# Reordering the state update, the two statistics aggregations and the residual add inside the attention stage's VectorE step

A Trainium2 kernel in raw Bass, reviewed for correctness before it was run.

## The reference

~~~python
import numpy as np
import jax
import jax.numpy as jnp
def _softmax(x, axis=-1):
    return jax.nn.softmax(x, axis=axis)
def _gelu(x):
    return jax.nn.gelu(x, approximate=True)
def _silu(x):
    return jax.nn.silu(x)
def _sigmoid(x):
    return jax.nn.sigmoid(x)
def _layernorm(x, axis=-1, eps=1e-05):
    m = jnp.mean(x, axis=axis, keepdims=True)
    v = jnp.var(x, axis=axis, keepdims=True)
    return (x - m) / jnp.sqrt(v + eps)
def _scatter_add(tgt, idx, src, axis=0):
    return tgt.at[idx].add(src)
def _segment_sum(src, seg, n):
    return jax.ops.segment_sum(src, seg, n)
kernel_name = 'mk_macaron_d1_jaxref_r4_aebc8a'
def setup_inputs(seed: int=0):
    np.random.seed(seed)
    _w = jnp.asarray
    def _L0_attn_setup():
        import jax, jax.numpy as jnp
        import numpy as np
        NUM_HEADS = 16
        LN_EPS = 1e-05
        FEAT_EPS = 0.0001
        key = jax.random.key(seed)
        ks = jax.random.split(key, 4)
        B, L, D = (2, 512, 256)
        scale = 0.02
        return {'x': jax.random.normal(ks[0], (B, L, D), dtype=jnp.float32), 'Wqkv': jax.random.normal(ks[1], (3 * D, D), dtype=jnp.float32) * scale, 'bqkv': jnp.zeros((3 * D,), dtype=jnp.float32), 'Wout': jax.random.normal(ks[2], (D, D), dtype=jnp.float32) * scale, 'bout': jnp.zeros((D,), dtype=jnp.float32), 'gamma': jnp.ones((D,), dtype=jnp.float32), 'beta': jnp.zeros((D,), dtype=jnp.float32)}
    _L0_attn_in = _L0_attn_setup()
    def _L0_ffn_setup():
        import jax, jax.numpy as jnp
        import numpy as np
        BLOCK = 16
        _GRID = jnp.array([0.0, 0.5, 1.0, 1.5, 2.0, 3.0, 4.0, 6.0], dtype=jnp.float32)
        _MID = jnp.array([0.25, 0.75, 1.25, 1.75, 2.5, 3.5, 5.0], dtype=jnp.float32)
        def fp4_quant_dequant(x):
            shape = x.shape
            xb = x.reshape(shape[:-1] + (shape[-1] // BLOCK, BLOCK))
            scale = jnp.max(jnp.abs(xb), axis=-1, keepdims=True) / 6.0
            scale = jnp.maximum(scale, jnp.float32(1e-12))
            xn = xb / scale
            idx = jnp.searchsorted(_MID, jnp.abs(xn))
            q = _GRID[idx] * jnp.sign(xn) * scale
            return q.reshape(shape)
        def fp4_linear(x, w):
            xq = fp4_quant_dequant(x)
            wq = fp4_quant_dequant(w)
            return jnp.einsum('bsk,nk->bsn', xq, wq)
        key = jax.random.key(seed)
        k1, k2, k3, k4 = jax.random.split(key, 4)
        H, I = (256, 704)
        x = jax.random.normal(k1, (4, 1024, H), dtype=jnp.float32)
        w_gate = jax.random.normal(k2, (I, H), dtype=jnp.float32) * 0.02
        w_up = jax.random.normal(k3, (I, H), dtype=jnp.float32) * 0.02
        w_down = jax.random.normal(k4, (H, I), dtype=jnp.float32) * 0.02
        return {'x': x, 'w_gate': w_gate, 'w_up': w_up, 'w_down': w_down}
    _L0_ffn_in = _L0_ffn_setup()
    _d = {'L0_attn_x': _L0_attn_in['x'], 'L0_attn_Wqkv': _L0_attn_in['Wqkv'], 'L0_attn_bqkv': _L0_attn_in['bqkv'], 'L0_attn_Wout': _L0_attn_in['Wout'], 'L0_attn_bout': _L0_attn_in['bout'], 'L0_attn_gamma': _L0_attn_in['gamma'], 'L0_attn_beta': _L0_attn_in['beta'], 'L0_ffn_w_gate': _L0_ffn_in['w_gate'], 'L0_ffn_w_up': _L0_ffn_in['w_up'], 'L0_ffn_w_down': _L0_ffn_in['w_down']}
    _x0 = _d['L0_attn_x']
    _d['L0_attn_x'] = jax.random.normal(jax.random.fold_in(jax.random.key(seed), 1), (16, 1024, 256), dtype=_x0.dtype)
    del _x0
    return _d
def reference(L0_attn_x, L0_attn_Wqkv, L0_attn_bqkv, L0_attn_Wout, L0_attn_bout, L0_attn_gamma, L0_attn_beta, L0_ffn_w_gate, L0_ffn_w_up, L0_ffn_w_down):
    def _L0_attn_ref(x, Wqkv, bqkv, Wout, bout, gamma, beta):
        import jax, jax.numpy as jnp
        import numpy as np
        NUM_HEADS = 16
        LN_EPS = 1e-05
        FEAT_EPS = 0.0001
        B, L, D = x.shape
        H = NUM_HEADS
        E = D // H
        qkv = x @ Wqkv.T + bqkv
        q, k, v = jnp.split(qkv, 3, axis=-1)
        q = q.reshape(B, L, H, E)
        k = k.reshape(B, L, H, E)
        v = v.reshape(B, L, H, E)
        q = (jax.nn.elu(q) + 1.0 + FEAT_EPS) / jnp.sqrt(jnp.asarray(E, q.dtype))
        k = jax.nn.elu(k) + 1.0 + FEAT_EPS
        kv = jnp.einsum('blhe,blhf->blhef', k, v)
        kv_cumsum = jnp.cumsum(kv, axis=1)
        k_cumsum = jnp.cumsum(k, axis=1)
        num = jnp.einsum('blhe,blhef->blhf', q, kv_cumsum)
        den = jnp.einsum('blhe,blhe->blh', q, k_cumsum)[..., None] + FEAT_EPS
        out = (num / den).reshape(B, L, D)
        out = out @ Wout.T + bout
        mu = jnp.mean(out, axis=-1, keepdims=True)
        var = jnp.var(out, axis=-1, keepdims=True)
        return (out - mu) / jnp.sqrt(var + LN_EPS) * gamma + beta
    def _L0_ffn_ref(x, w_gate, w_up, w_down):
        import jax, jax.numpy as jnp
        import numpy as np
        BLOCK = 16
        _GRID = jnp.array([0.0, 0.5, 1.0, 1.5, 2.0, 3.0, 4.0, 6.0], dtype=jnp.float32)
        _MID = jnp.array([0.25, 0.75, 1.25, 1.75, 2.5, 3.5, 5.0], dtype=jnp.float32)
        def fp4_quant_dequant(x):
            shape = x.shape
            xb = x.reshape(shape[:-1] + (shape[-1] // BLOCK, BLOCK))
            scale = jnp.max(jnp.abs(xb), axis=-1, keepdims=True) / 6.0
            scale = jnp.maximum(scale, jnp.float32(1e-12))
            xn = xb / scale
            idx = jnp.searchsorted(_MID, jnp.abs(xn))
            q = _GRID[idx] * jnp.sign(xn) * scale
            return q.reshape(shape)
        def fp4_linear(x, w):
            xq = fp4_quant_dequant(x)
            wq = fp4_quant_dequant(w)
            return jnp.einsum('bsk,nk->bsn', xq, wq)
        gate = fp4_linear(x, w_gate)
        y = fp4_linear(x, w_up)
        h = jax.nn.silu(gate) * y
        return fp4_linear(h, w_down)
    x = L0_attn_x
    x = x + 0.5 * _L0_ffn_ref(_layernorm(x, axis=-1), L0_ffn_w_gate, L0_ffn_w_up, L0_ffn_w_down)
    x = x + _L0_attn_ref(_layernorm(x, axis=-1), L0_attn_Wqkv, L0_attn_bqkv, L0_attn_Wout, L0_attn_bout, L0_attn_gamma, L0_attn_beta)
    x = x + 0.5 * _L0_ffn_ref(_layernorm(x, axis=-1), L0_ffn_w_gate, L0_ffn_w_up, L0_ffn_w_down)
    return x
_drawn_inputs = setup_inputs
def setup_inputs(seed=0):
    import zlib
    import numpy as np
    out = dict(_drawn_inputs(seed))
    spreads = {'L0_attn_bqkv': (0.0, 0.1),
     'L0_attn_bout': (0.0, 0.1),
     'L0_attn_gamma': (1.0, 0.2),
     'L0_attn_beta': (0.0, 0.1)}
    factors = {'L0_ffn_w_gate': 3.281, 'L0_ffn_w_up': 3.259, 'L0_ffn_w_down': 3.286}
    for name, (base, spread) in spreads.items():
        noise = np.random.default_rng([zlib.crc32(name.encode()), seed]).standard_normal(out[name].shape)
        drawn = base * np.exp(spread * noise) if base else spread * noise
        out[name] = jnp.asarray(drawn.astype(out[name].dtype))
    for name, factor in factors.items():
        out[name] = (out[name] * factor).astype(out[name].dtype)
    return out
~~~

## The kernel before

This version passed the check below.

Parts that the change does not touch are left out, as marked.

~~~python
from contextlib import ExitStack
from dataclasses import dataclass
from typing import Callable
import math
import concourse.bass as bass
from concourse import mybir
F32 = mybir.dt.float32
F16 = mybir.dt.float16
BF16 = mybir.dt.bfloat16
I16 = mybir.dt.int16
I32 = mybir.dt.int32
ALU = mybir.AluOpType
ACT = mybir.ActivationFunctionType
AXX = mybir.AxisListType.X
RMAX = bass.bass_isa.ReduceOp.max
P = 128
D = 256
DC = D // P
INNER = 704
SUB = P // 2
BLK = 16
XB = D // BLK
HB = INNER // BLK
HEADS, E = 16, 16
LN_EPS = 1e-5
FEAT_EPS = 1e-4
MIN_SCALE = 1e-12
EXP_MASK = 0x7F800000
HALF_MIN = 2.0 ** -14
TO_CODE = 1.5 * 2.0 ** 32
RPOW2_BITS = float((2 * 127 + 14) << 23)
WS = 2.0 ** 13
HL = 2 * INNER
HLC = HL // P
HIC = -(-INNER // P)
GU_SLICES = [(0, 512), (512, 1024), (1024, 2 * INNER)]
def blocks(ap):
    return ap.rearrange("p (b k) -> p b k", k=BLK)
def over_block(ap, n):
    return ap.unsqueeze(2).to_broadcast([ap.shape[0], n, BLK])
def column(ap, t):
    return ap[:, bass.ds(t, 1)]
def valid(t, n):
    return not isinstance(t, int) or 0 <= t < n
TURN = 8
ATTN_TURN = 4
# ... lines 47 to 53 left out
FIRST, DEPTH = 12, 6
# ... lines 55 to 72 left out
def macaron(nc, x, wqkv, bqkv, wout, bout, gamma, beta, wg, wu, wd, out):
    B, L, _ = x.shape
    N = B * L // P
    CH = L // P
    x_t = x.rearrange("b (c p) d -> (b c) p d", p=P)
    out_t = out.rearrange("b (c p) d -> (b c) p d", p=P)
    with ExitStack() as whole:
        def sem(name):
            return whole.enter_context(nc.semaphore(name))
        def sbuf(name, shape, dt=F32, scope=whole):
            return scope.enter_context(nc.sbuf_tensor(name, shape, dt))
# ... lines 84 to 95 left out
        A = attention_constants(sbuf, N)
# ... lines 97 to 265 left out
def prepare_ffn(nc, sem, scratch, wg, wu, wd, wgu_hi, wgu_lo, wd_hi, wd_lo, unscale, ident, ident16, minus_half, eps, minus_one, offsets):
    COLS = DC * INNER
    NB = COLS // BLK
    RT = INNER // SUB
    GATE_UP, DOWN = (0, 1), 2
    PREPARED = 9
    with ExitStack() as scope:
# ... lines 273 to 292 left out
        first_tile = scope.enter_context(nc.psum_tensor("ps_first_tile", [P, 3, 512]))
        ps = scope.enter_context(nc.psum_tensor("ps_prep", [P, 5, 1024], F16))
# ... lines 295 to 364 left out
        def values(dve, w):
            dve.wait_ge(odd_ready, w + 1)
            mark(nc.vector.tensor_scalar(q[w].bitcast(I16), odd[w].bitcast(I16), TO_CODE, TO_CODE, ALU.add, ALU.subtract))
            then(dve, nc.vector.tensor_scalar(scale[w], scale[w], up2[:, w:w + 1], None, ALU.mult))
            nc.vector.tensor_tensor(blocks(raw[w]), blocks(q[w]), over_block(scale[w], NB), ALU.mult).then_inc(val_ready, 1)
# ... lines 370 to 449 left out
FFN_SEMS = ("added", "neg_mean", "var", "var_eps", "rstd", "shift", "xn", "x_scale_hi", "x_scale_lo", "x_split", "turn", "xT_even", "xT_odd",
            "gate_done", "up_done", "silu", "h", "h_scale_hi", "h_unscale", "h_scale_lo", "h_split", "hT_even", "hT_odd",
            "down_done", "h_top", "h_pow2", "h_rpow2", "amax", "scale", "inv", "y", "quarter", "odd", "q")
X_AHEAD = 4
W = INNER + D
# ... lines 455 to 463 left out
FFN_PLACES = (ffn_places(hT=(0, 2816), h_hl=(5632, 8448), q=(11264, 13184), hx=(15104, 18944), y=22784, quarter=26624, odd=28544, silu=30464, xT=(33280, 34304),
# ... lines 465 to 467 left out
def ffn(nc, S, T, at, N, half, x_sb, x_t, out_t, wgu_hi, wgu_lo, wd_hi, wd_lo, unscale, minus_half, eps, minus_one, offsets,
        x_loaded, attn_added, stored):
    base, round_base = half * N, half * (N + X_AHEAD)
    with ExitStack() as scope:
# ... lines 472 to 476 left out
        def psum(name, shape, dt=F32):
            return scope.enter_context(nc.psum_tensor(f"ffn{half}_{name}", shape, dt))
# ... lines 479 to 508 left out
        def freed(eng, name, t, bufs, per=1):
            before = t + base - bufs + 1
            if not (isinstance(before, int) and before <= 0):
                eng.wait_ge(S[name], before * per)
        def turned(eng, name, t, par):
            eng.wait_ge(S[name + ("_even", "_odd")[par]], (t + base - par) * 8 + 16)
        def turned_before(eng, name, t, par):
            if not (isinstance(t + base, int) and t + base < 2):
                turned(eng, name, t - 2, par)
        def round_ready(eng, name, r):
            eng.wait_ge(S[name], r + X_AHEAD + round_base + 1)
        def round_freed(eng, name, r, bufs):
            before = r + X_AHEAD + round_base - bufs + 1
            if not (isinstance(before, int) and before <= 0):
                eng.wait_ge(S[name], before)
        def in_round(r):
            if not valid(r, N) and not valid(r + X_AHEAD, N):
                return None
            return slice(0 if valid(r, N) else INNER, W if valid(r + X_AHEAD, N) else INNER)
        def blocks_in(cols):
            return slice(cols.start // BLK, cols.stop // BLK)
        def load(sp, t):
            if not (isinstance(t, int) and t == 0):
                sp.wait_ge(x_loaded, t * 16)
                sp.sem_inc(S["turn"], 1)
# ... lines 534 to 555 left out
        def vector_step(dve, i, par):
# ... lines 557 to 581 left out
            if valid(ta, N):
                ready(dve, "down_done", ta)
                ready(dve, "h_unscale", ta)
                nc.vector.scalar_tensor_tensor(x_sb[:, ta, :], ps_down[:, 0:D], column(h_unscale, ta), x_sb[:, ta, :], ALU.mult, ALU.add).then_inc(S["added"], 1)
            if front:
                round_ready(dve, "scale", i)
# ... lines 588 to 593 left out
            if back:
# ... lines 595 to 597 left out
                if valid(tx - 1, N):
                    freed(dve, "x_split", tx - 1, 2)
                nc.vector.tensor_scalar(q[oth][:, back].bitcast(I16), odd[:, back].bitcast(I16), TO_CODE, TO_CODE, ALU.add, ALU.subtract).then_inc(S["q"], 1)
            if valid(th, N):
                ready(dve, "h_top", th)
# ... lines 603 to 608 left out
            if valid(th, N):
                ready(dve, "h_pow2", th)
                nc.vector.tensor_scalar(h_rpow2[par][:].bitcast(I32), h_pow2[par][:].bitcast(I32), -1.0, RPOW2_BITS, ALU.mult, ALU.add).then_inc(S["h_rpow2"], 1)
        def gpsimd_step(pool, i, par):
            th, tx, ts = i - 2, i + 2, i + 5
            oth = 1 - par
            if valid(ts, N):
                ready(pool, "var", ts)
                freed(pool, "xn", ts, 2)
                nc.gpsimd.tensor_tensor(rstd[oth][:], var[oth][:], eps[:], ALU.add).then_inc(S["var_eps"], 1)
            if valid(tx, N):
                round_ready(pool, "q", i - 2)
                ready(pool, "x_scale_lo", tx)
                turned_before(pool, "xT", tx, par)
                nc.gpsimd.tensor_tensor(blocks(x_hl[par][:, 0:D]), blocks(q[par][:, INNER:]), over_block(x_scale_hi[par][:], XB), ALU.mult)
            if valid(ts, N):
                ready(pool, "var_eps", ts)
                nc.gpsimd.tensor_tensor(rstd[oth][:], rstd[oth][:], minus_half[:, 0:1], ALU.pow).then_inc(S["rstd"], 1)
            if valid(tx, N):
                nc.gpsimd.tensor_tensor(blocks(x_hl[par][:, D:]), blocks(q[par][:, INNER:]), over_block(x_scale_lo[par][:], XB), ALU.mult).then_inc(S["x_split"], 1)
            if valid(ts, N):
                ready(pool, "rstd", ts)
                pool.sem_inc(S["turn"], 1)
                nc.gpsimd.tensor_scalar(shift[oth][:], neg_mean[oth][:], 16.0, rstd[oth][:], ALU.mult, ALU.mult).then_inc(S["shift"], 1)
# ... lines 633 to 638 left out
        def scalar_step(act, i, par):
            oth = 1 - par
            tg, ts, tm, tn = i, i - 1, i + 6, i + 5
            back = in_round(i - 1)
            if valid(tg, N):
# ... lines 644 to 660 left out
            if valid(tm, N):
                ready(act, "neg_mean", tm)
                freed(act, "var_eps", tm, 2)
            if valid(ts, N):
                ready(act, "h_rpow2", ts)
                freed(act, "h_split", ts, 2)
                nc.scalar.activation(h_scale_hi[oth][:], scale[oth][:, 0:HB], ACT.Copy, scale=h_rpow2[oth][:]).then_inc(S["h_scale_hi"], 1)
                nc.scalar.activation(column(h_unscale, ts), h_pow2[oth][:], ACT.Copy, scale=unscale[:, 2:3]).then_inc(S["h_unscale"], 1)
            if valid(tm, N):
                nc.scalar.activation(squares[par][:], x_sb[:, tm, :], ACT.Square, bias=neg_mean[par][:], scale=1.0 / 16.0, accum_out=var[par][:]).then_inc(S["var"], 1)
# ... lines 671 to 676 left out
            if back:
                round_ready(act, "quarter", i - 1)
                round_freed(act, "q", i - 1, 1)
                if half == 1 and isinstance(i, int) and i == 1 - X_AHEAD:
                    act.wait_ge(T["num_done"], N)
                nc.scalar.activation(odd[:, back], quarter[:, back], ACT.Identity, bias=offsets[:, 1:2], scale=HALF_MIN / 4.0).then_inc(S["odd"], 1)
            if valid(tn, N):
# ... lines 684 to 710 left out
ATTN_SEMS = ("sums", "stats", "var", "rstd", "shift", "xn", "x_hi", "x_split", "turn", "xT_even", "xT_odd", "qk_done", "relu", "exp", "feat", "k_even", "k_odd",
             "q_feat", "q_rows", "v_done", "v_nat", "v_own", "v_eo_even", "v_eo_odd", "kT_done", "k_nat", "scores_done", "masked", "kv_done", "kv_first", "kv_second",
             "mid", "before", "num_done", "den", "rden", "o_ready", "o_hi", "o_split", "oT_even", "oT_odd", "proj_done",
             "z_sums", "z_stats", "z_gamma", "x_beta", "consts", "w_turned")
PAIRS = P // (2 * E)
VW = E + 1
QT = 3 * DC
@dataclass
class Constants:
# ... lines 720 to 723 left out
    one: object
    rows: object
    causal: object
    diag: object
    even: object
    odd: object
    of_pair: object
    of_pair_eps: object
    eps2: object
    own: object
    ones3: object
    bout3: object
    feat_eps: object
    keep: object
def attention_constants(sbuf, N):
    def sb(name, shape, dt=F32):
        return sbuf("attn_" + name, shape, dt)
    return Constants(sb("w_hi", [P, QT + DC, DC, P], F16), sb("w_lo", [P, QT + DC, DC, P], F16), sb("unscale", [P, 2]), sb("o_scale", [P, 3]), sb("one", [P, 1]),
                     sb("rows", [P, 3, D]), sb("causal", [P, SUB]), sb("diag", [P, DC, 2 * PAIRS]), sb("even", [P, 1]), sb("odd", [P, 1]),
                     sb("of_pair", [P, 2]), sb("of_pair_eps", [P, 2]), sb("eps2", [P, 2]), sb("own", [P, DC, PAIRS]), sb("ones3", [P, P], BF16), sb("bout3", [P, D], BF16),
                     sb("feat_eps", [P, 1]), sb("keep", [P, N]))
ATTN_PLACES = {"o": 8352, "oT": (1024, 2048), "o_hl": (9376, 4096), "mid": (5632, 6176), "before": (6720, 7264), "first": 7808, "second": 11264, "k_nat": 12352, "zg": 13376,
               "k_eo": (15104, 17152), "scores": 19200, "v_nat": (23296, 24384), "v_eo": (25472, 27648), "q_feat": (29824, 30848), "q_rows": (31872, 33920),
               "expo": (35968, 38016), "xT": (40064, 41088), "x_hl": (42112, 43136), "xn": 44160,
               "bn6": 45184, "z_bn6": 45216, "mv": (45248, 45280), "rstd": (45376, 45408), "shift": (45440, 45472),
               "den": 45568, "rden": 45632}
def attention(nc, S, at, N, x_sb, A, ident, minus_half, eps, F, attn_added, set_up):
    unscale, o_scale, one, rows, causal, diag, even, odd, of_pair, of_pair_eps, eps2, own, ones3, bout3, feat_eps, keep = (
        A.unscale, A.o_scale, A.one, A.rows, A.causal, A.diag, A.even, A.odd, A.of_pair, A.of_pair_eps, A.eps2, A.own, A.ones3, A.bout3, A.feat_eps, A.keep)
    with ExitStack() as scope:
        def sb(name, shape, dt=F32):
            return at("attn_" + name, ATTN_PLACES[name], shape, dt)
        def pair(name, shape, dt=F32):
            return [at(f"attn_{name}{j}", ATTN_PLACES[name][j], shape, dt) for j in range(2)]
        def psum(name, shape, dt=F32):
            return scope.enter_context(nc.psum_tensor("attn_" + name, shape, dt))
        bn6 = sb("bn6", [P, 6])
        mv = pair("mv", [P, 4])
        rstd = pair("rstd", [P, 2])
        shift = pair("shift", [P, 1])
        xn = sb("xn", [P, D])
        x_hl = pair("x_hl", [P, 2 * D], F16)
        xT = pair("xT", [P, 2 * DC, P], F16)
        expo = pair("expo", [P, 2 * DC, P])
        q_feat = pair("q_feat", [P, DC, P])
        q_rows = pair("q_rows", [P, DC, 2, P])
        k_eo = pair("k_eo", [P, DC, 2, 2, SUB])
        k_nat = sb("k_nat", [P, D])
        v_nat = pair("v_nat", [P, 2, HEADS // 2, VW])
        v_eo = pair("v_eo", [P, 2, 2, HEADS // 2, VW])
        scores = sb("scores", [P, 2, DC, 2, 2, SUB])
        first, second = sb("first", [P, DC, PAIRS, VW]), sb("second", [P, DC, PAIRS, VW])
        mid = pair("mid", [P, DC, PAIRS, VW])
        before = pair("before", [P, DC, PAIRS, VW])
        den, rden = sb("den", [P, HEADS]), sb("rden", [P, HEADS])
        o = sb("o", [P, D])
        o_hl = pair("o_hl", [P, 2 * D], F16)
        oT = pair("oT", [P, 2 * DC, P], F16)
        z_bn6 = sb("z_bn6", [P, 6])
        zg = sb("zg", [P, D])
        ps_qk = psum("ps_qk", [P, 2 * DC, P])
        ps_kT_first = psum("ps_kT_first", [P, 512])
        ps_sc = psum("ps_sc", [P, 2, DC, 2, 2, SUB])
        ps_v_second = psum("ps_v_second", [P, 512])
        ps_num = psum("ps_num", [P, 2, 512])
        ps_z = psum("ps_z", [P, 512])
        def ready(eng, name, t, k=1, per=1):
            eng.wait_ge(S[name], t * per + k)
        def freed(eng, name, t, bufs, per=1):
            before = t - bufs + 1
            if not (isinstance(before, int) and before <= 0):
                eng.wait_ge(S[name], before * per)
        def last_turned(eng, name):
            eng.wait_ge(F[name], N * 8)
        def half(s):
            return slice(s * SUB, (s + 1) * SUB)
        def quarter(u):
            return slice(u * SUB // 2, (u + 1) * SUB // 2)
        ps_kT, ps_v = ps_kT_first[:, 0:D], ps_v_second[:, 0:D]
        WIDE = DC * PAIRS * VW
        num = ps_num[:, :, 0:WIDE].rearrange("p g (h w) -> p g h w", w=VW)
        def half_state(s):
            return (ps_kT_first, ps_v_second)[s][:, D:D + WIDE]
        def by_head(ap):
            return ap.rearrange("p c k w -> p (c k) w")
        def own_head():
            return own[:].rearrange("p c k -> p (c k)").unsqueeze(2).to_broadcast([P, DC * PAIRS, VW])
        def placed(eng, t, par):
            eng.wait_ge(S[("v_eo_even", "v_eo_odd")[par]], (t - par) * 16 + 32)
        def turned(eng, name, t, par):
            eng.wait_ge(S[name + ("_even", "_odd")[par]], (t - par) * 8 + 16)
        def turned_before(eng, name, t, par):
            if not (isinstance(t, int) and t < 2):
                turned(eng, name, t - 2, par)
        def sync_step(sp, i, par):
            tx, tv, to, oth = i + 3, i + 1, i - 1, 1 - par
            even_odd = ("_even", "_odd")[oth]
            if valid(tv, N):
                ready(sp, "v_nat", tv)
                sp.sem_inc(S["turn"], 1)
                freed(sp, "num_done", tv, 2)
                sp.sem_inc(S["turn"], 1)
                for a in range(2):
                    sp.dma_start(v_eo[oth][half(a), 1 - a, a], v_nat[oth][half(1 - a), a]).then_inc(S["v_eo" + even_odd], 16)
            if valid(to, N):
                ready(sp, "o_split", to)
                sp.sem_inc(S["turn"], 1)
                freed(sp, "proj_done", to, 2)
                sp.sem_inc(S["turn"], 1)
                sp.dma_start_transpose(oT[oth][:], o_hl[oth][:]).then_inc(S["oT" + even_odd], 16)
            if valid(tx, N):
                ready(sp, "x_split", tx)
                sp.sem_inc(S["turn"], 1)
                freed(sp, "v_done", tx, 2)
                sp.sem_inc(S["turn"], 1)
                sp.dma_start_transpose(xT[oth][:], x_hl[oth][:]).then_inc(S["xT" + even_odd], 16)
        def vector_step(dve, i, par):
            oth = 1 - par
            ts, tf, tm, tz, ta = i + 4, i + 1, i - 1, i - 3, i - 4
            if valid(ts, N):
                if isinstance(ts, int) and ts == 0:
                    dve.wait_ge(S["consts"], CONSTS)
                dve.wait_ge(F["added"], ts + 1)
                freed(dve, "stats", ts, 1)
                freed(dve, "shift", ts, 2)
                nc.vector.bn_stats(bn6[:], x_sb[:, ts, :]).then_inc(S["sums"], 1)
            if valid(tz, N):
                ready(dve, "proj_done", tz)
                freed(dve, "z_stats", tz, 1)
                if not (isinstance(tz, int) and tz < 2):
                    dve.wait_ge(S["rstd"], tz + 5)
                nc.vector.bn_stats(z_bn6[:], ps_z[:, 0:D]).then_inc(S["z_sums"], 1)
            if valid(tm, N):
                ready(dve, "scores_done", tm)
                nc.vector.tensor_tensor(scores[:].rearrange("p g c s j q -> p (g c s j) q"), ps_sc[:].rearrange("p g c s j q -> p (g c s j) q"),
                                        causal[:].unsqueeze(1).to_broadcast([P, 4 * PAIRS, SUB]), ALU.mult).then_inc(S["masked"], 1)
            if valid(tz, N):
                ready(dve, "z_sums", tz)
            if valid(ts, N):
                ready(dve, "sums", ts)
            if valid(ta, N):
                ready(dve, "x_beta", ta)
                dve.wait_ge(S["rstd"], ta + 7)
                ready(dve, "z_gamma", ta)
                nc.vector.scalar_tensor_tensor(x_sb[:, ta, :], zg[:], rstd[par][:, 1:2], x_sb[:, ta, :], ALU.mult, ALU.add).then_inc(attn_added, 1)
            if valid(tz, N):
                nc.vector.bn_aggr(mv[oth][:, 2:4], z_bn6[:]).then_inc(S["z_stats"], 1)
            if valid(ts, N):
                nc.vector.bn_aggr(mv[par][:, 0:2], bn6[:]).then_inc(S["stats"], 1)
            if valid(i, N) and not (isinstance(i, int) and i == 0):
                ready(dve, "mid", tm)
                ready(dve, "kv_second", tm)
                freed(dve, "num_done", i, 2)
                nc.vector.scalar_tensor_tensor(by_head(before[par][:]), by_head(mid[oth][:]), column(keep, i), by_head(second[:]), ALU.mult, ALU.add).then_inc(S["before"], 1)
            if valid(tz, N):
                ready(dve, "z_stats", tz)
                nc.vector.scalar_tensor_tensor(zg[:], ps_z[:, 0:D], mv[oth][:, 2:3], rows[:, 1, :], ALU.subtract, ALU.mult).then_inc(S["z_gamma"], 1)
            if valid(tm, N):
                ready(dve, "num_done", tm)
                nc.vector.tensor_scalar(den[:].rearrange("p (g h) -> p g h", g=2), num[:, :, :, E], 4.0 * FEAT_EPS, o_scale[:, 2:3], ALU.add, ALU.mult).then_inc(S["den"], 1)
            if valid(tf, N):
                ready(dve, "exp", tf)
                nc.vector.scalar_tensor_tensor(expo[oth][:], ps_qk[:], unscale[:, 0:1], expo[oth][:], ALU.mult, ALU.max).then_inc(S["feat"], 1)
            if valid(tm, N):
                ready(dve, "den", tm)
                nc.vector.reciprocal(rden[:], den[:]).then_inc(S["rden"], 1)
            if valid(tm, N):
                ready(dve, "rden", tm)
                freed(dve, "o_split", tm, 1)
                if isinstance(tm, int) and tm == 0:
                    last_turned(dve, "hT_odd")
                nc.vector.tensor_tensor(o[:].rearrange("p (g h e) -> p g h e", g=2, e=E), num[:, :, :, 0:E],
                                        rden[:].rearrange("p (g h) -> p g h", g=2).unsqueeze(3).to_broadcast([P, 2, HEADS // 2, E]), ALU.mult).then_inc(S["o_ready"], 1)
            if valid(i, N) and not (isinstance(i, int) and i == N - 1):
                ready(dve, "kv_done", i)
                freed(dve, "before", i, 1)
                nc.vector.scalar_tensor_tensor(by_head(second[:]), half_state(1).rearrange("p (h w) -> p h w", w=VW), column(keep, i + 1), own_head(), ALU.mult, ALU.mult).then_inc(S["kv_second"], 1)
            if valid(i, N):
                ready(dve, "kv_done", i)
                freed(dve, "mid", i, 1)
                if isinstance(i, int) and i == 0:
                    last_turned(dve, "hT_even")
                nc.vector.tensor_tensor(by_head(first[:]), half_state(0).rearrange("p (h w) -> p h w", w=VW), own_head(), ALU.mult).then_inc(S["kv_first"], 1)
        def gpsimd_step(pool, i, par):
            oth = 1 - par
            tn, tx, tm, to, tb, tz = i + 3, i + 2, i - 1, i - 2, i - 3, i - 3
            if isinstance(i, int) and i == -1:
                pool.wait_ge(F["q"], N + X_AHEAD)
                for j in range(2):
                    nc.gpsimd.memset(v_nat[j][:], 1.0).then_inc(set_up, 1)
                    nc.gpsimd.memset(v_eo[j][:], 0.0).then_inc(set_up, 1)
            if isinstance(i, int) and i == 1:
                last_turned(pool, "hT_even")
                nc.gpsimd.memset(before[0][:], 0.0).then_inc(set_up, 1)
                pool.wait_ge(set_up, 5)
            if isinstance(tn, int) and tn == 0:
                pool.wait_ge(S["consts"], CONSTS)
                for j in range(2):
                    nc.gpsimd.memset(x_hl[j][:, D - 1:D], 1.0)
                    nc.gpsimd.memset(x_hl[j][:, 2 * D - 1:], 0.0)
            if valid(i, N):
                ready(pool, "feat", i)
                freed(pool, "scores_done", i, 2)
                pool.sem_inc(S["turn"], 1)
                k = expo[par][:, DC:2 * DC, :].rearrange("p c (s t) -> p c s t", s=2)
                nc.gpsimd.tensor_scalar(k_eo[par][:, :, :, 0, :], k, FEAT_EPS, even[:], ALU.add, ALU.mult).then_inc(S["k_even"], 1)
                nc.gpsimd.tensor_scalar(k_eo[par][:, :, :, 1, :], k, FEAT_EPS, odd[:], ALU.add, ALU.mult).then_inc(S["k_odd"], 1)
            if valid(to, N):
                ready(pool, "o_hi", to)
                nc.gpsimd.tensor_tensor(o_hl[par][:, D:], o[:], o_hl[par][:, 0:D], ALU.subtract).then_inc(S["o_split"], 1)
            if valid(tm, N):
                ready(pool, "kv_first", tm)
                if not (isinstance(tm, int) and tm == 0):
                    pool.wait_ge(S["before"], tm)
                freed(pool, "num_done", tm, 2)
                nc.gpsimd.tensor_tensor(by_head(mid[oth][:]), by_head(before[oth][:]), by_head(first[:]), ALU.add).then_inc(S["mid"], 1)
            if valid(tx, N):
                ready(pool, "x_hi", tx)
                nc.gpsimd.tensor_tensor(x_hl[par][:, D:2 * D - 1], xn[:, 0:D - 1], x_hl[par][:, 0:D - 1], ALU.subtract).then_inc(S["x_split"], 1)
            both = slice(0 if valid(tn, N) else 1, 2 if valid(tz, N) else 1)
            if valid(tn, N):
                ready(pool, "stats", tn)
                freed(pool, "xn", tn, 2)
            if valid(tz, N):
                ready(pool, "z_stats", tz)
                if not (isinstance(tz, int) and tz < 2):
                    pool.wait_ge(attn_added, tz - 1)
            if valid(tn, N) or valid(tz, N):
                nc.gpsimd.tensor_tensor(rstd[oth][:, both], mv[oth][:].rearrange("p (s two) -> p s two", two=2)[:, both, 1], eps2[:, both], ALU.add).then_inc(S["var"], 1)
                pool.wait_ge(S["var"], i + 4)
                nc.gpsimd.tensor_tensor(rstd[oth][:, both], rstd[oth][:, both], minus_half[:, both], ALU.pow).then_inc(S["rstd"], 1)
            if valid(tn, N):
                pool.wait_ge(S["rstd"], i + 4)
                pool.sem_inc(S["turn"], 1)
                nc.gpsimd.tensor_scalar(shift[oth][:], mv[oth][:, 0:1], -1.0, rstd[oth][:, 0:1], ALU.mult, ALU.mult).then_inc(S["shift"], 1)
            if valid(tb, N):
                nc.gpsimd.tensor_tensor(x_sb[:, tb, :], x_sb[:, tb, :], rows[:, 2, :], ALU.add).then_inc(S["x_beta"], 1)
        def scalar_step(act, i, par):
            oth = 1 - par
            tn, tf, to = i + 3, i + 1, i - 2
            if valid(to, N):
                ready(act, "o_ready", to)
                turned_before(act, "oT", to, par)
                nc.scalar.activation(o_hl[par][:, 0:D], o[:], ACT.Copy).then_inc(S["o_hi"], 1)
            if valid(i, N):
                ready(act, "feat", i)
                freed(act, "num_done", i, 2)
                nc.scalar.activation(q_feat[par][:], expo[par][:, 0:DC, :], ACT.Identity, bias=feat_eps[:]).then_inc(S["q_feat"], 1)
                for j in range(2):
                    last = nc.scalar.activation(q_rows[par][:, :, j, :], expo[par][:, 0:DC, :], ACT.Identity, bias=of_pair_eps[:, j:j + 1], scale=of_pair[:, j:j + 1])
                last.then_inc(S["q_rows"], 1)
            if valid(tf, N):
                if isinstance(tf, int) and tf == 0:
                    act.wait_ge(S["consts"], CONSTS)
                    act.wait_ge(F["q"], N + X_AHEAD)
                ready(act, "qk_done", tf)
                freed(act, "q_feat", tf, 2)
                freed(act, "q_rows", tf, 2)
                freed(act, "k_odd", tf, 2)
                freed(act, "kT_done", tf, 2)
                nc.scalar.activation(expo[oth][:], ps_qk[:], ACT.Relu, bias=one[:], scale=unscale[:, 1:2]).then_inc(S["relu"], 1)
                if isinstance(tf, int) and tf == 0:
                    act.wait_ge(set_up, 4)
                ready(act, "v_done", tf)
                freed(act, "kv_done", tf, 2)
                if not (isinstance(tf, int) and tf < 2):
                    placed(act, tf - 2, oth)
                nc.scalar.activation(v_nat[oth][:].rearrange("p a j w -> p (a j) w")[:, :, 0:E], blocks(ps_v), ACT.Copy, scale=unscale[:, 0:1]).then_inc(S["v_nat"], 1)
                ready(act, "relu", tf)
                nc.scalar.activation(expo[oth][:], expo[oth][:], ACT.Exp, scale=-1.0).then_inc(S["exp"], 1)
            if valid(i, N):
                ready(act, "kT_done", i)
                freed(act, "kv_done", i, 1)
                if isinstance(i, int) and i == 0:
                    act.wait_ge(F["h_split"], N)
                nc.scalar.activation(k_nat[:], ps_kT, ACT.Identity, bias=feat_eps[:]).then_inc(S["k_nat"], 1)
            if valid(tf, N):
                ready(act, "v_nat", tf)
                freed(act, "num_done", tf, 2)
                for a in range(2):
                    last = nc.scalar.activation(v_eo[oth][half(a), a, a], v_nat[oth][half(a), a], ACT.Copy)
                last.then_inc(S["v_own"], 1)
            if valid(tn, N):
                ready(act, "shift", tn)
                freed(act, "x_split", tn, 1)
                nc.scalar.activation(xn[:], x_sb[:, tn, :], ACT.Identity, bias=shift[oth][:], scale=rstd[oth][:, 0:1]).then_inc(S["xn"], 1)
            if valid(tn, N):
                ready(act, "xn", tn)
                turned_before(act, "xT", tn, oth)
                nc.scalar.activation(x_hl[oth][:, 0:D - 1], xn[:, 0:D - 1], ACT.Copy).then_inc(S["x_hi"], 1)
        def three_terms(aT):
            return [(aT[:, c], w, c % DC) for c, w in [(c, A.w_hi) for c in range(2 * DC)] + [(c, A.w_lo) for c in range(DC)]]
        def tensor_step(pe, i, par):
            oth = 1 - par
# ... lines 1018 to 1036 left out
            if valid(tf, N):
                if valid(i, N):
                    ready(pe, "v_nat", i)
                    if not (isinstance(i, int) and i == 0):
                        pe.wait_ge(S["kv_second"], i)
                for n, (aT, w, k) in enumerate(terms):
                    last = nc.tensor.matmul(ps_v.rearrange("p (t m) -> p t m", t=DC), aT, w[:, 2 * DC:QT, k], start=(n == 0), stop=(n == len(terms) - 1))
                last.then_inc(S["v_done"], 1)
            if valid(tn, N):
                if isinstance(tn, int) and tn == 0:
                    pe.wait_ge(F["y"], N + X_AHEAD)
                ready(pe, "mid", tn)
                if not (isinstance(tn, int) and tn == 0):
                    pe.wait_ge(S["before"], tn)
                ready(pe, "q_feat", tn)
                placed(pe, tn, oth)
# ... lines 1053 to 1059 left out
            if valid(tn, N):
# ... lines 1061 to 1067 left out
                for c in range(DC):
                    for s, st in enumerate((before, mid)):
                        for g in range(2):
                            last = nc.tensor.matmul(num[half(s), g, c * PAIRS:(c + 1) * PAIRS, :], q_feat[oth][half(g), c, half(s)], st[oth][half(g), c],
                                                    start=False, stop=True, skip_group_check=True)
                last.then_inc(S["num_done"], 1)
            if valid(i, N):
                for c in range(DC):
# ... lines 1076 to 1080 left out
            if valid(i, N):
                ready(pe, "k_nat", i)
                pe.sem_inc(S["turn"], 1)
                ready(pe, "v_nat", i + 1 if valid(tf, N) else i)
                if not valid(tf, N):
                    pe.wait_ge(S["kv_second"], N - 1)
                pe.sem_inc(S["turn"], 1)
                for c in range(DC):
# ... lines 1089 to 1106 left out
CONSTS = 14
def prepare_attention(nc, sem, S, scratch, CH, wqkv, bqkv, wout, bout, gamma, beta, ident, top, all_powers_at, A):
    unscale, o_scale, rows, diag, of_pair, eps2, bout3, keep = A.unscale, A.o_scale, A.rows, A.diag, A.of_pair, A.eps2, A.bout3, A.keep
    taken = 0
    def sb(shape, dt=F32):
# ... lines 1112 to 1131 left out
    LOADS = 5 + 2 * DC + 2 * (HEADS // 2)
# ... lines 1133 to 1156 left out
    def gpsimd(pool):
        nc.gpsimd.memset(causal_all, 1.0).then_inc(filled, 1)
        nc.gpsimd.memset(diag[:], 1.0).then_inc(filled, 1)
        nc.gpsimd.memset(keep[:], 1.0).then_inc(filled, 1)
        nc.gpsimd.memset(A.feat_eps[:], FEAT_EPS).then_inc(done, 1)
        nc.gpsimd.memset(A.ones3[:], 1.0).then_inc(done, 1)
# ... lines 1163 to 1171 left out
        nc.gpsimd.affine_select(out=diag[:], in_=diag[:], compare_op=ALU.is_ge, fill=0.0, base=E - 1,
                                pattern=[[0, DC], [E, 2 * PAIRS]], channel_multiplier=-1).then_inc(diag_ready, 1)
        nc.gpsimd.memset(keep[:].rearrange("p (b c) -> p b c", c=CH)[:, :, 0:1], 0.0).then_inc(done, 1)
    def masks(act):
        act.wait_ge(causal_ready, 1)
# ... lines 1177 to 1179 left out
    def centre(pool):
        pool.wait_ge(loaded, 16 * LOADS)
        nc.gpsimd.tensor_tensor(raw[:, 0:QT, 0:D - 1], raw[:, 0:QT, 0:D - 1], raw[:, 0:QT, D - 1:D].to_broadcast([P, QT, D - 1]), ALU.subtract).then_inc(centred, 1)
        pool.wait_ge(centred, 1)
        nc.gpsimd.tensor_scalar(raw[:, 0:2 * DC, D - 1], bias_in[:, 0:2 * DC], 1.0, None, ALU.add).then_inc(with_bias, 1)
        nc.gpsimd.tensor_scalar(raw[:, 2 * DC:QT, D - 1], bias_in[:, 2 * DC:QT], 0.0, None, ALU.add).then_inc(with_bias, 1)
    n_step = 0
    def mark(ins):
# ... lines 1188 to 1193 left out
    def tops(dve):
        dve.wait_ge(diag_ready, 1)
        nc.vector.tensor_reduce(A.even[:], diag[:].rearrange("p c (j a) -> p c a j", a=2)[:, 0, 0, :], AXX, ALU.max).then_inc(even_ready, 1)
        nc.vector.tensor_reduce(in_pair, diag[:, 0, :].rearrange("p (j a) -> p j a", a=2), AXX, ALU.max).then_inc(pair_ready, 1)
        nc.vector.tensor_tensor(A.own[:], diag[:, :, 0:PAIRS], diag[:, :, PAIRS:], ALU.add).then_inc(done, 1)
        dve.wait_ge(with_bias, 2)
        for w, at in enumerate(parts):
            last = nc.vector.tensor_reduce(top[:, w:w + 1], raw_all[:, at], AXX, ALU.max, apply_absolute_value=True)
        last.then_inc(top_ready, 1)
        dve.wait_ge(even_ready, 1)
        nc.vector.tensor_scalar(A.odd[:], A.even[:], -1.0, 1.0, ALU.mult, ALU.add).then_inc(done, 1)
        dve.wait_ge(pair_ready, 1)
        then(dve, nc.vector.tensor_tensor(of_pair[:], in_pair[:, 0:2], in_pair[:, 2:4], ALU.add))
        nc.vector.tensor_scalar(A.of_pair_eps[:], of_pair[:], FEAT_EPS, None, ALU.mult).then_inc(done, 1)
    def tops_made(pe):
# ... lines 1209 to 1235 left out
    def bias(dve, k):
# ... lines 1237 to 1248 left out
        if k == 6:
            dve.wait_ge(step, n_step)
            mark(nc.vector.scalar_tensor_tensor(rest, part3[1], ident[0:3, 1:2], rest, ALU.mult, ALU.add))
        if k == 7:
            dve.wait_ge(zero_rows, 1)
            dve.wait_ge(step, n_step)
            nc.vector.scalar_tensor_tensor(bout3[0:3, :], spare, ident[0:3, 2:3], rest, ALU.mult, ALU.add).then_inc(done, 1)
        if k == 8:
            nc.vector.tensor_scalar(eps2[:, 1:2], z_up, LN_EPS, z_up, ALU.mult, ALU.mult).then_inc(done, 1)
    return AttentionWeights(load, load_v, load_rows, gpsimd, masks, centre, tops, tops_made, take_powers, powers, upper, lower, bias, turn, turned)
_INS = ["L0_attn_x", "L0_attn_Wqkv", "L0_attn_bqkv", "L0_attn_Wout", "L0_attn_bout", "L0_attn_gamma", "L0_attn_beta",
        "L0_ffn_w_gate", "L0_ffn_w_up", "L0_ffn_w_down"]
def kernel(**inputs):
# ... lines 1262 to 1267 left out
    for name in _INS:
        a = _np.ascontiguousarray(inputs[name])
        arrays[f"in_{name}"] = a
        args.append(nc.dram_tensor(f"in_{name}", a.shape, _mybir.dt.from_np(a.dtype), kind="ExternalInput").ap())
    shape = arrays["in_L0_attn_x"].shape
    args.append(nc.dram_tensor("out", shape, _mybir.dt.float32, kind="ExternalOutput").ap())
# ... lines 1274 to 1277 left out
~~~

## The change

The VectorE step of the linear-attention pipeline is reordered so that the running state `before` for chunk `i` is produced as soon as `mid` and `kv_second` are available. The two `bn_aggr` instructions follow it, and the final residual add into `x_sb` moves behind them. GpSimd and TensorE, which wait for `before`, `stats` and `z_stats`, should then start earlier. The arithmetic and the increments per step are unchanged.

~~~diff
--- before.py
+++ after.py
@@ -860,22 +860,22 @@
             if valid(tz, N):
                 ready(dve, "z_sums", tz)
             if valid(ts, N):
                 ready(dve, "sums", ts)
+            if valid(i, N) and not (isinstance(i, int) and i == 0):
+                ready(dve, "mid", tm)
+                ready(dve, "kv_second", tm)
+                freed(dve, "num_done", i, 2)
+                nc.vector.scalar_tensor_tensor(by_head(before[par][:]), by_head(mid[oth][:]), column(keep, i), by_head(second[:]), ALU.mult, ALU.add).then_inc(S["before"], 1)
+            if valid(tz, N):
+                nc.vector.bn_aggr(mv[oth][:, 2:4], z_bn6[:]).then_inc(S["z_stats"], 1)
+            if valid(ts, N):
+                nc.vector.bn_aggr(mv[par][:, 0:2], bn6[:]).then_inc(S["stats"], 1)
             if valid(ta, N):
                 ready(dve, "x_beta", ta)
                 dve.wait_ge(S["rstd"], ta + 7)
                 ready(dve, "z_gamma", ta)
                 nc.vector.scalar_tensor_tensor(x_sb[:, ta, :], zg[:], rstd[par][:, 1:2], x_sb[:, ta, :], ALU.mult, ALU.add).then_inc(attn_added, 1)
-            if valid(tz, N):
-                nc.vector.bn_aggr(mv[oth][:, 2:4], z_bn6[:]).then_inc(S["z_stats"], 1)
-            if valid(ts, N):
-                nc.vector.bn_aggr(mv[par][:, 0:2], bn6[:]).then_inc(S["stats"], 1)
-            if valid(i, N) and not (isinstance(i, int) and i == 0):
-                ready(dve, "mid", tm)
-                ready(dve, "kv_second", tm)
-                freed(dve, "num_done", i, 2)
-                nc.vector.scalar_tensor_tensor(by_head(before[par][:]), by_head(mid[oth][:]), column(keep, i), by_head(second[:]), ALU.mult, ALU.add).then_inc(S["before"], 1)
             if valid(tz, N):
                 ready(dve, "z_stats", tz)
                 nc.vector.scalar_tensor_tensor(zg[:], ps_z[:, 0:D], mv[oth][:, 2:3], rows[:, 1, :], ALU.subtract, ALU.mult).then_inc(S["z_gamma"], 1)
             if valid(tm, N):
~~~

## The check

The check is the build for the chip, then a run in the instruction-level simulator with its race detector on. The run must end, and the outputs must be finite and agree with the reference within bounds. The ways it can end:

A. it passes
B. a data race: two accesses to the same memory (SBUF, PSUM or DRAM) that nothing orders, a PSUM bank conflict among them
C. a semaphore race: a wait that different increments can meet, or an increment or clear that is not ordered with a wait and can change what the wait sees
D. deadlock or hang: instructions wait on each other for ever, whether the build finds the cycle, the simulator stops, or the run times out
E. NaN or inf turns up in an output or on the way
F. wrong values: finite, but they differ from the reference by more than the check allows
G. a read of memory that was never written or still holds another tile's data, or an access out of bounds
H. the build refuses the kernel: no space, an operand or instruction that the hardware rules do not allow, or a check of the builder such as low-precision accumulation
I. the chip stops the program with an error

## The review, before the run

Only the order of four groups in `vector_step` changes. The questions are which waits now come too early to cover something, and whether a moved wait closes a cycle.

**Deadlock.** `before(i)` now stalls DVE ahead of `z_stats(i-3)`, `stats(i+4)` and `attn_added(i-4)`.
- It needs `mid(i-1)`, `kv_second(i-1)` and `num_done(i-2)`.
- `mid(i-1)` is made in GpSimd step `i`, after `feat(i)`, `o_hi(i-2)` and `kv_first(i-1)`. All three come from DVE step `i-1`, or from ACT work fed by it.
- GpSimd step `i` asks for `stats(i+3)` and `z_stats(i-3)` only after `mid`. Its previous step used `stats(i+2)`, `z_stats(i-4)` and `attn_added >= i-5`, all from earlier DVE steps.
- No cycle was found.

**Counts.** Each group still increments once per valid trip. At `i=4` the waits are `mid >= 4`, `kv_second >= 4`, `num_done >= 3`, `x_beta >= 1`, `rstd >= 7` and `z_gamma >= 1`. All are reachable. At `i=N-1`, `kv_second >= N-1` matches its N-1 increments.

**`mv`.** The `bn_aggr` into `mv[par][:, 0:2]` is protected from GpSimd's older reads by `freed(dve, "shift", ts, 2)`. The `bn_aggr` into `mv[oth][:, 2:4]` is protected by `dve.wait_ge(S["rstd"], tz + 5)`. DVE's own older read of `mv[oth][:, 2:3]`, at step `i-2`, is covered by the `z_gamma` wait in step `i-1`. Safe.

**`bn6`, `z_bn6`.** The `sums` and `z_sums` waits still precede the aggregations. Safe.

**`rstd`.** GpSimd rewrites it behind `pool.wait_ge(attn_added, tz - 1)`, which names the residual add explicitly and does not rely on `z_stats`. Safe.

**`before`, `second`, `mid`.** `freed(dve, "before", i, 1)` still guards the rewrite of `second`. GpSimd waits on `S["before"]` before reusing `mid`. Safe.

**Seam with the second FFN.** In the last step, `i=N+3`, only the residual add is valid, so its order is unchanged.

**`zg`, the least trusted place.** There is one buffer. The residual add for `ta=i-4` reads `zg[:]`. Later in the same step, the `z_gamma` instruction for `tz=i-3` overwrites all of `zg[:]`.

There is no explicit free wait on that write, only `ready(dve, "z_stats", tz)`. In the old order the `bn_aggr` that increments `z_stats` stood behind the residual add. Waiting for `z_stats >= tz+1` therefore also meant that the earlier read had completed.

In the new order `bn_aggr` is in front of the add. At `i=4`, `z_stats` reaches 2 before the add of chunk 0 is issued. The wait `z_stats >= 2` then says nothing about that add. The add increments `attn_added`, and DVE does not wait on it before writing `zg`. Steps 4 through N+2, with N=128, all contain this pair back to back.

Both accesses are on one engine, so in-order execution would probably still give correct values. The question is whether the detector accepts queue order for a write after a read. The passing code suggests that it does not:
- `freed(dve, "stats", ts, 1)` protects `bn6`, which only DVE reads.
- `freed(dve, "z_stats", tz, 1)` protects `z_bn6` in the same way.
- `freed(dve, "before", i, 1)` protects `second`, also private to DVE.
- ACT waits on its own `q_feat` and `q_rows` before rewriting `expo`.

Every other visible reuse on one engine has an explicit or implied completion wait. The Trainium skill's VectorE page says the pipeline drain is not a data-visibility fence. It demonstrates this for reads after writes, so the write-after-read case stays less certain.

**Numerics, shapes, initialisation.** Operands are identical, no new buffer appears, and nothing is read before its first write.

Chances: A 25%, B 69%, C 1%, D 2%, E 0.5%, F 1%, G 0.5%, H 0.5%, I 0.5%.

Forecast: B

## The result

The version failed with a data race.

~~~text
RaceCondition: Single-core race (core 0)
WRITE(attn_zg_175) without proper synchronization with prior op READ(attn_zg_175) which is DVE instruction #1811, but this WRITE is only synchronized with DVE instructions through #1809.
Prior Instruction I-3088 : DVE TensorScalarPtr wait:S[attn_z_gamma]>=1 out=[dt.float32@x_sb_set:[[32768, 128], [1, 256]]] in=[dt.float32@attn_zg_175_set:[[256, 128], [1, 256]], dt.float32@attn_rstd0_138_set+1:[[2, 128], [1, 1]], dt.float32@x_sb_set:[[32768, 128], [1, 256]]] op0=AluOpType.mult reverse0=False op1=AluOpType.add reverse1=False apply_transpose=False is_tensor_scalar_addr=False is_scalar_tensor_tensor=True is_tensor_tensor_scan=False negate_second_output=False  update:S[attn_added]++1
Current Instruction I-3090 : DVE TensorScalarPtr wait:S[attn_z_stats]>=2 out=[dt.float32@attn_zg_175_set:[[256, 128], [1, 256]]] in=[dt.float32@attn_ps_z_set:[[512, 128], [1, 256]], dt.float32@attn_mv1_137_set+2:[[4, 128], [1, 1]], dt.float32@attn_rows_set+256:[[768, 128], [1, 256]]] op0=AluOpType.subtract reverse0=False op1=AluOpType.mult reverse1=False apply_transpose=False is_tensor_scalar_addr=False is_scalar_tensor_tensor=True is_tensor_tensor_scan=False negate_second_output=False  update:S[attn_z_gamma]++1
~~~

## The repair

A later version passed the same check. Against the failing version:

~~~diff
--- before.py
+++ after.py
@@ -855,34 +855,38 @@
                 nc.vector.bn_stats(z_bn6[:], ps_z[:, 0:D]).then_inc(S["z_sums"], 1)
             if valid(tm, N):
                 ready(dve, "scores_done", tm)
                 nc.vector.tensor_tensor(scores[:].rearrange("p g c s j q -> p (g c s j) q"), ps_sc[:].rearrange("p g c s j q -> p (g c s j) q"),
                                         causal[:].unsqueeze(1).to_broadcast([P, 4 * PAIRS, SUB]), ALU.mult).then_inc(S["masked"], 1)
             if valid(tz, N):
                 ready(dve, "z_sums", tz)
             if valid(ts, N):
                 ready(dve, "sums", ts)
-            if valid(i, N) and not (isinstance(i, int) and i == 0):
-                ready(dve, "mid", tm)
-                ready(dve, "kv_second", tm)
-                freed(dve, "num_done", i, 2)
-                nc.vector.scalar_tensor_tensor(by_head(before[par][:]), by_head(mid[oth][:]), column(keep, i), by_head(second[:]), ALU.mult, ALU.add).then_inc(S["before"], 1)
+            if valid(tz, N) or valid(ts, N):
+                dve.sem_inc(S["turn"], 1)
             if valid(tz, N):
                 nc.vector.bn_aggr(mv[oth][:, 2:4], z_bn6[:]).then_inc(S["z_stats"], 1)
             if valid(ts, N):
                 nc.vector.bn_aggr(mv[par][:, 0:2], bn6[:]).then_inc(S["stats"], 1)
             if valid(ta, N):
                 ready(dve, "x_beta", ta)
                 dve.wait_ge(S["rstd"], ta + 7)
                 ready(dve, "z_gamma", ta)
                 nc.vector.scalar_tensor_tensor(x_sb[:, ta, :], zg[:], rstd[par][:, 1:2], x_sb[:, ta, :], ALU.mult, ALU.add).then_inc(attn_added, 1)
+            if valid(i, N) and not (isinstance(i, int) and i == 0):
+                ready(dve, "mid", tm)
+                ready(dve, "kv_second", tm)
+                freed(dve, "num_done", i, 2)
+                nc.vector.scalar_tensor_tensor(by_head(before[par][:]), by_head(mid[oth][:]), column(keep, i), by_head(second[:]), ALU.mult, ALU.add).then_inc(S["before"], 1)
             if valid(tz, N):
                 ready(dve, "z_stats", tz)
+                if valid(ta, N):
+                    dve.wait_ge(attn_added, ta + 1)
                 nc.vector.scalar_tensor_tensor(zg[:], ps_z[:, 0:D], mv[oth][:, 2:3], rows[:, 1, :], ALU.subtract, ALU.mult).then_inc(S["z_gamma"], 1)
             if valid(tm, N):
                 ready(dve, "num_done", tm)
                 nc.vector.tensor_scalar(den[:].rearrange("p (g h) -> p g h", g=2), num[:, :, :, E], 4.0 * FEAT_EPS, o_scale[:, 2:3], ALU.add, ALU.mult).then_inc(S["den"], 1)
             if valid(tf, N):
                 ready(dve, "exp", tf)
                 nc.vector.scalar_tensor_tensor(expo[oth][:], ps_qk[:], unscale[:, 0:1], expo[oth][:], ALU.mult, ALU.max).then_inc(S["feat"], 1)
             if valid(tm, N):
                 ready(dve, "den", tm)
~~~

## Which parts matter

Each of these was run through the same check:

- only the part of the repair at lines 864 to 868 (from `if valid(i, N) and not (isinstance(i, int) and i == 0):`) of the failing version: deadlocked ("DeadlockException: Deadlock detected! / simulate(): machine quiescent with 10 timeline(s) still parked — deadlock: /   core 0 I-10658: parked on DeviceAcquire { device: Engine { engine: PE, component: WAIT_STAGE }, role: OTHER, parts: DeviceParts { mask: 65535, mode: 0 } }")
- only the part of the repair at lines 878 to 880 (from `if valid(tz, N):`) of the failing version: failed with a data race ("RaceCondition: Single-core race (core 0) / WRITE(attn_before1_166) without proper synchronization with prior op WRITE(attn_before1_166) which is DVE instruction #1773, but this WRITE is only synchronized with DVE instructions through #1771. / Prior Instruction I-2988 : DVE TensorScalarPtr wait:S[attn_kv_second]>=1 out=[dt.float32@attn_before1_166_set:[[136, 128], [1, 136]]] in=[dt.float32@attn_mid0_163_set:[[136, 128], [1, 136]], dt.float32@attn_keep_set+1:[[128, 128], [1, 1]], dt.float32@attn_second_162_set:[[136, 128], [1, 136]]] op0=AluOpType.mult rev")

## Why

**The fault.** `zg` is one buffer, used twice in a row by VectorE in each step from 4 to N+2. The residual add for `ta = i - 4` reads `zg[:]`. The z_gamma instruction for `tz = i - 3` then overwrites it. The only wait between the two is `ready(dve, "z_stats", tz)`.

In the old order, the `bn_aggr` that increments `z_stats` stood behind the add. VectorE's wait for that increment therefore also covered the add, which stood earlier in the same queue. The change moved the `bn_aggr` in front of the add. The same wait, with the same value, now covers only instructions up to the `bn_aggr`.

**Reaching the message.** The write waits for `S[attn_z_stats]>=2`, which is `tz + 1`, so `tz = 1` and `i = 4`. The prior read waits for `S[attn_z_gamma]>=1`, so `ta = 0` and again `i = 4`. This is the first step with both `ta` and `tz` valid: `zg` is first written at `i = 3`, where `ta = -1`.

The queue at that point holds the z_stats `bn_aggr`, the stats `bn_aggr`, the add and the z_gamma write. The read is #1811 and the write is ordered only through #1809. That gap of two fits the z_stats `bn_aggr` as #1809. Every step from 4 to N+2 has the same pair.

**What removes it.** The repair keeps both `bn_aggr` instructions in front of the add. It inserts, before the z_gamma write,

`if valid(ta, N): dve.wait_ge(attn_added, ta + 1)`

The add for `ta` is increment number `ta + 1` of `attn_added`, so the wait names the read itself. It is a real completion wait, not a way around the checker. The guard fits, because there is no add to wait for at `i = 3`.

**What does not.** Moving the `before` block behind the add cannot order `zg`. The `bn_aggr` would still precede the add, and the waits for `mid`, `kv_second` and `num_done` do not name the add. No printed line waits on `turn`, so `dve.sem_inc(S["turn"], 1)` gives no order to `zg` either. Why those two edits were made is not settled.

**The partial runs.** Neither run isolates the wait, because each splits the move of the `before` block.

- Lines 864 to 868 alone delete the block and put only the `turn` increment in its place, so no printed line increments `S["before"]`. In code order, the deleted block stood in the upper half of VectorE's step. The rewrite of `second` stands below it, behind `freed(dve, "before", i, 1)`. At `i = 1` that asks for `before >= 1`, which can never come. GpSimd's `pool.wait_ge(S["before"], tm)` and TensorE's `pe.wait_ge(S["before"], tn)` also depend on it. The parked PE instruction in the message cannot be matched to a line.
- Lines 878 to 880 alone add a second copy of the block. The prior write in the message reads `attn_keep_set+1`, which is `column(keep, 1)`, so `i = 1`. The copy in the same step writes `before1` again without waiting for the first. That race is made by the split, and it stops the run before step 4.

**Smallest repair.** Keep the failing order and add only the `attn_added` wait (not run). No cycle is visible: the add is already ahead in the same queue and waits on nothing behind it. The evidence does not settle whether the early `before` position then passes the whole check.

## On a chip

Harm is not shown. Both accesses are on VectorE, whose queue the TensorE page of the Trainium skill calls strict FIFO, so the earlier add should read each `zg` element before the later instruction writes it. Between two instructions with no wait, the VectorE page measures stale data for a read after a write and reports no measurement for a write after a read, so this stays an inference.

## The review in hindsight

The review was right, in both the letter and the buffer. The deciding step was to ask what the old order had supplied for free: "Waiting for `z_stats >= tz+1` therefore also meant that the earlier read had completed." It then tested the new order with numbers: "At `i=4`, `z_stats` reaches 2 before the add of chunk 0 is issued." The tool's message carries the same values, `S[attn_z_stats]>=2` and `S[attn_z_gamma]>=1`.

It also named the missing wait, "The add increments `attn_added`, and DVE does not wait on it before writing `zg`", which is the wait that the repair adds.

The open point was whether the checker accepts queue order for a write after a read on one engine. The review judged it from the passing code, while calling the case less certain, where `bn6`, `z_bn6` and `second` each have a completion wait although only VectorE reads them. That was sound evidence, and the remaining 25% for a pass was a fair reserve. No real flaw was found.

## What to carry to other kernels

When instructions on one engine are reordered, list for each wait the earlier instructions it covered only because the signalling instruction stood behind them, then check each one against the new order. Give single-buffered scratch special attention: this checker does not accept queue order alone between a read and a later write on VectorE. A wait on the reading instruction's own semaphore, at the count of that read, still names the read after a reorder, but it would deadlock if the reader were moved behind it on the same engine. When testing parts of a repair that moves a block, keep the deletion and the insertion together, or the run may report a fault of the split.
